# A change to a kernel

A Trainium2 kernel in raw Bass. Each change is traced through the code before it is run; then its result is given, and at the end why.

## The inputs

From the reference program:

~~~python
kernel_name = 'mk_seq_preln_d1_jaxref_r2_fc97ed'
_drawn_inputs = setup_inputs
def setup_inputs(seed: int=0):
    np.random.seed(seed)
    _w = jnp.asarray
    def _L0_attn_setup():
        import jax, jax.numpy as jnp
        import numpy as np
        EPS = 1e-08
        def unit_projection(x):
            f = jnp.fft.fft(x)
            f = f / (jnp.abs(f) + EPS)
            return jnp.fft.ifft(f).real
        def bind(a, b):
            return jnp.fft.ifft(jnp.fft.fft(a) * jnp.fft.fft(b)).real
        def unbind(s, a):
            return jnp.fft.ifft(jnp.fft.fft(s) * jnp.conj(jnp.fft.fft(a))).real
        key = jax.random.key(seed)
        B, S, D = (4, 2048, 512)
        ks = jax.random.split(key, 7)
        scale = 1.0 / np.sqrt(D)
        x = jax.random.normal(ks[0], (B, S, D), dtype=jnp.float32)
        Wq = jax.random.uniform(ks[1], (D, D), jnp.float32, -scale, scale)
        bq = jax.random.uniform(ks[2], (D,), jnp.float32, -scale, scale)
        Wk = jax.random.uniform(ks[3], (D, D), jnp.float32, -scale, scale)
        bk = jax.random.uniform(ks[4], (D,), jnp.float32, -scale, scale)
        Wv = jax.random.uniform(ks[5], (D, D), jnp.float32, -scale, scale)
        bv = jax.random.uniform(ks[6], (D,), jnp.float32, -scale, scale)
        return {'x': x, 'Wq': Wq, 'bq': bq, 'Wk': Wk, 'bk': bk, 'Wv': Wv, 'bv': bv}
    _L0_attn_in = _L0_attn_setup()
    def _L0_ffn_setup():
        import jax, jax.numpy as jnp
        import numpy as np
        DIM = 512
        DEPTH = 7
        PAR = 8
        N_NODES = 2 ** (DEPTH + 1) - 1
        WIDTH = PAR * N_NODES
        key = jax.random.key(seed)
        k1, k2, k3, k4 = jax.random.split(key, 4)
        init_k = float(np.sqrt(1.0 / DIM))
        init_k2 = float(np.sqrt(1.0 / ((DEPTH + 1) * PAR)))
        oldx = jax.random.normal(k1, (4, 1024, DIM), dtype=jnp.float32)
        W_in = jax.random.uniform(k2, (WIDTH, DIM), jnp.float32, -init_k, init_k)
        b_in = jax.random.uniform(k3, (WIDTH,), jnp.float32, -init_k, init_k)
        W_out = jax.random.uniform(k4, (DIM, WIDTH), jnp.float32, -init_k2, init_k2)
        return {'oldx': oldx, 'W_in': W_in, 'b_in': b_in, 'W_out': W_out}
    _L0_ffn_in = _L0_ffn_setup()
    _d = {'L0_attn_x': _L0_attn_in['x'], 'L0_attn_Wq': _L0_attn_in['Wq'], 'L0_attn_bq': _L0_attn_in['bq'], 'L0_attn_Wk': _L0_attn_in['Wk'], 'L0_attn_bk': _L0_attn_in['bk'], 'L0_attn_Wv': _L0_attn_in['Wv'], 'L0_attn_bv': _L0_attn_in['bv'], 'L0_ffn_W_in': _L0_ffn_in['W_in'], 'L0_ffn_b_in': _L0_ffn_in['b_in'], 'L0_ffn_W_out': _L0_ffn_in['W_out']}
    _x0 = _d['L0_attn_x']
    _d['L0_attn_x'] = jax.random.normal(jax.random.fold_in(jax.random.key(seed), 1), (2, 4096, 512), dtype=_x0.dtype)
    del _x0
    return _d
def setup_inputs(seed=0):
    import zlib
    import numpy as np
    out = dict(_drawn_inputs(seed))
    spreads = {}
    factors = {'L0_ffn_b_in': 5.354}
    for name, (base, spread) in spreads.items():
        noise = np.random.default_rng([zlib.crc32(name.encode()), seed]).standard_normal(out[name].shape)
        drawn = base * np.exp(spread * noise) if base else spread * noise
        out[name] = jnp.asarray(drawn.astype(out[name].dtype))
    for name, factor in factors.items():
        out[name] = (out[name] * factor).astype(out[name].dtype)
    return out
~~~

## The kernel

This version passes the check below. Parts that the changes do not touch are left out, as marked.

~~~python
from contextlib import ExitStack
import concourse.bass as bass
from concourse import mybir
P = 128
D = 512
KT = D // P
SEQ = 4096
TOK = 8192
T = 256
J = T // P
NB = TOK // T
SEQ_BLOCKS = SEQ // T
TREES = 8
NODES = 255
INNER = 127
WIDTH = TREES * 2 * P
HB = D // 2
NCOS = HB + 1
MIRRORED = list(range(NCOS)) + list(range(D - 1, NCOS - 1, -1))
ALU = mybir.AluOpType
ACT = mybir.ActivationFunctionType
F32 = mybir.dt.float32
F16 = mybir.dt.float16
I32 = mybir.dt.int32
AX_X = mybir.AxisListType.X
RMAX = bass.bass_isa.ReduceOp.max
X_SCALE = 2.0 ** 11
LN_EPS = 1e-5
UNIT_EPS = 1e-8
ONE_EXP = 1 << 23
TOP = 14
A_DOWN = 2.0 ** -10
TABLE_SCALE = 2.0 ** 14
IDFT_SCALE = 2.0 / D / TABLE_SCALE
Q, K, V, G_IN, G_OUT = range(5)
GROUPS = 5
SCALE_ORDER = (Q, G_IN, K, G_OUT, V)
TURN_Q, TURN_K, TURN_V, TURN_IN, TURN_OUT = (SCALE_ORDER.index(g) + 1 for g in (Q, K, V, G_IN, G_OUT))
PIECES = 4
PEEK_KEPT = 34
ARENA = 24064
class Pieces:
    count = 0
def build(nc, x, wq, wk, wv, b_qkv, w_in_t, b_in_t, w_out_t, dft, table_hi, table_lo, table_sp, ln_eps_d, ident_d, path_d,
          flags, keep_d, out):
    with ExitStack() as ctx:
        def sb(name, shape, dt=F32):
            return ctx.enter_context(nc.sbuf_tensor(name, shape, dt))
        def sem(name):
            return ctx.enter_context(nc.semaphore(name))
        wf_hi = sb("wf_hi", [P, 3, KT, D], F16)
        wf_lo = sb("wf_lo", [P, 3, KT, D], F16)
        win_mem = sb("win_mem", [P, KT * WIDTH])
        wout_mem = sb("wout_mem", [P, 2 * TREES * D])
        half = KT * WIDTH // 2
        win_hi = win_mem[:, 0:half].bitcast(F16).rearrange("p (k w) -> p k w", k=KT)
        win_lo = win_mem[:, half:].bitcast(F16).rearrange("p (k w) -> p k w", k=KT)
        wout_hi = wout_mem[:, 0:half].bitcast(F16).rearrange("p (m d) -> p m d", d=D)
# ... lines 59 to 64 left out
        flag = sb("flag", [P, 2])
        keep = sb("keep", [P, NB + 1])
        bias_f = sb("bias_f", [P, KT, 3])
        bias_im0 = sb("bias_im0", [P, 3])
        bias_in = sb("bias_in", [P, 2, TREES])
        thr = sb("thr", [P, TREES])
        eps_s = sb("eps_s", [P, 3])
        eps_sp = sb("eps_sp", [96, 1])
        ln_eps = sb("ln_eps", [P, 1])
        s_logit = sb("s_logit", [P, 1])
        s_act = sb("s_act", [P, 1])
        s_out = sb("s_out", [P, 1])
# ... lines 77 to 79 left out
        sc = sb("sc", [P, GROUPS])
        inv = sb("inv", [P, GROUPS])
        arena = sb("arena", [P, ARENA])
# ... lines 83 to 97 left out
        xr = take(J * D).rearrange("p (j d) -> p j d", j=J)
# ... lines 99 to 128 left out
        dft_s = ffn_mem[:, 0:2048].rearrange("p (k f) -> p k f", k=KT)
        wnat_s = ffn_mem[:, 2048:8192].rearrange("p (x k d) -> p x k d", x=3, k=KT)
        wout_s = ffn_mem
        peek_s = arena[:, 0:2 * TREES * D // 2]
        wf_s = arena[:, 4096:4096 + 3 * KT * D].rearrange("p (x k f) -> p x k f", x=3, k=KT)
        win_s = wout_mem[:, :]
        b_nat = sb("b_nat", [P, KT, 3])
        fb_s = sb("fb_s", [P, KT, 3])
        bank_a = [ctx.enter_context(nc.psum_tensor(f"bank_a{n}", [P, D], F32)) for n in range(3)]
        bank_b = [ctx.enter_context(nc.psum_tensor(f"bank_b{n}", [P, D], F32)) for n in range(2)]
        bank_c = [ctx.enter_context(nc.psum_tensor(f"bank_c{n}", [P, D], F32)) for n in range(3)]
        const_in = sem("const_in")
# ... lines 141 to 143 left out
        win_in = sem("win_in")
        peek_in = sem("peek_in")
        peek_abs = sem("peek_abs")
        wout_in = sem("wout_in")
        cleared = sem("cleared")
        fw_full = sem("fw_full")
        fw_copied = sem("fw_copied")
        fb_full = sem("fb_full")
        fb_copied = sem("fb_copied")
        scanned = sem("scanned")
        peak_kept = sem("peak_kept")
        grp_max = sem("grp_max")
        grp_all = sem("grp_all")
        grp_step = sem("grp_step")
        scaled = sem("scaled")
        consts_done = sem("consts_done")
        wf_hi_done = sem("wf_hi_done")
        wf_lo_done = sem("wf_lo_done")
# ... lines 162 to 224 left out
        def steps(eng, step):
            step(-1, False, True, True)
            step(0, True, True, True)
            with eng.Fori(1, NB - 2) as i:
                step(i, True, True, True)
            step(NB - 2, True, True, False)
            step(NB - 1, True, False, False)
        def chunks(flat):
            w = flat.shape[1] // PIECES
            return [flat[:, c * w:(c + 1) * w] for c in range(PIECES)]
        N_CONST = 7
        block = ctx.enter_context(nc.Block())
        @block.sync
        def _(sp):
            sp.dma_start(dft_s, dft.rearrange("(k p) f -> p k f", p=P)).then_inc(dft_in, 16)
            sp.dma_start(b_nat[:, :, :], b_qkv).then_inc(dft_in, 16)
            sp.dma_start(wnat_s[:, Q], wq.rearrange("(k p) d -> p k d", p=P)).then_inc(proj_in[Q], 16)
            sp.dma_start(ident[:, :], ident_d).then_inc(ident_in, 16)
            sp.dma_start(xa, x_v[0]).then_inc(x_loaded, 16)
            sp.dma_start(wnat_s[:, K], wk.rearrange("(k p) d -> p k d", p=P)).then_inc(proj_in[K], 16)
            sp.dma_start(wnat_s[:, V], wv.rearrange("(k p) d -> p k d", p=P)).then_inc(proj_in[V], 16)
            sp.dma_start(win_s.rearrange("p (k w) -> p k w", k=KT),
                         w_in_t.rearrange("(k p) w -> p k w", p=P)).then_inc(win_in, 16)
            sp.dma_start(bias_in[:, :, :], b_in_t.rearrange("p (c t) -> p c t", c=2)).then_inc(win_in, 16)
            sp.dma_start(path[:, :], path_d).then_inc(const_in, 16)
            sp.dma_start(flag[:, :], flags).then_inc(const_in, 16)
            sp.dma_start(keep[:, :], keep_d).then_inc(const_in, 16)
            sp.dma_start(tab_hi[:, :, :], table_hi.rearrange("(k p) n -> p k n", p=P)).then_inc(const_in, 16)
            sp.dma_start(tab_lo[:, :, :], table_lo.rearrange("(k p) n -> p k n", p=P)).then_inc(const_in, 16)
            sp.dma_start(tab_sp[:, :], table_sp).then_inc(const_in, 16)
            sp.dma_start(ln_eps[:, :], ln_eps_d).then_inc(const_in, 16)
            w_out_v = w_out_t.rearrange("(m p) d -> p m d", p=P)
            for h in range(2):
                if h:
                    sp.wait_ge(peak_kept, PEEK_KEPT)
                sp.dma_start(peek_s.rearrange("p (m d) -> p m d", d=D),
                             w_out_v[:, h * TREES:(h + 1) * TREES, :]).then_inc(peek_in, 16)
            sp.wait_ge(fw_full, 3 * KT)
            sp.wait_ge(fb_full, 1)
            sp.dma_start(wout_s.rearrange("p (m d) -> p m d", d=D), w_out_v).then_inc(wout_in, 16)
            def held(value):
                return value if isinstance(value, int) else sp.snap(sp.to_reg(value))
            def step(i, ffn, attn, nxt):
                n = i + 1
                normalised, copied, loaded = held(J * (n + 1)), held(16 * (n + 1)), held(16 * (n + 1))
                residual, first, second = held(J * i + J), held(J * i + 1), held(J * i + 2)
                if attn:
                    sp.wait_ge(consts_done, 1)
                    if ffn:
                        sp.wait_ge(x1_ready, residual)
                    sp.wait_ge(x_loaded, loaded)
                    sp.dma_start(xr, xa).then_inc(xr_ready, 16)
                if nxt:
                    sp.wait_ge(consts_done, 1)
                    sp.wait_ge(ln1_done, normalised)
                    sp.wait_ge(xr_ready, copied)
                    sp.dma_start(xa, x_v[n + 1]).then_inc(x_loaded, 16)
                if ffn:
                    for j, have in enumerate((first, second)):
                        sp.wait_ge(consts_done, 1)
                        sp.wait_ge(y_ready, have)
                        sp.dma_start(out_v[i][:, j, :], y[:, j, :]).then_inc(y_stored, 16)
            steps(sp, step)
            sp.wait_ge(y_stored, 16 * J * NB)
# ... lines 289 to 439 left out
        def _(act):
            def std(n, mv, rs, have, done):
                act.wait_ge(have, J * (n + 1))
                act.activation(rs[:, :], mv[:, :, 1], ACT.Sqrt, bias=ln_eps[:, 0:1],
                               scale=X_SCALE ** -2).then_inc(done, 1)
            def high(bank, dst, full, count, done):
                act.wait_ge(full, count)
                act.activation(dst, bank[:, :].rearrange("p (k t) -> p k t", k=2), ACT.Copy).then_inc(done, 1)
# ... lines 448 to 467 left out
            def root(n, q):
                act.wait_ge(ss_ready, 3 * n + q + 1)
                act.activation(mag[:, q], mag[:, q], ACT.Sqrt).then_inc(root_ready, 1)
# ... lines 471 to 478 left out
            def act_high(i, t):
                act.wait_ge(masked_ready, TREES * i + t + 1)
                act.activation(a_hi[:, 2 * t:2 * t + 2, :],
                               masked[:, t % 2, :].rearrange("p (c t) -> p c t", c=2), ACT.Copy,
                               scale=s_act[:, 0:1]).then_inc(a_hi_ready, 1)
            def fold_copy(g):
                act.wait_ge(fw_full, g + 1)
                act.activation(wf_s[:, g // KT, g % KT, :], bank_c[g % 3][:, :], ACT.Copy).then_inc(fw_copied, 1)
            def weight_high(src, dst, g, turn, done):
                act.wait_ge(scaled, turn)
                act.activation(dst, src, ACT.Copy, scale=sc[:, g:g + 1]).then_inc(done, 1)
            def projection_high(q, turn):
                weight_high(wf_s[:, q].rearrange("p k f -> p (k f)"), wf_hi[:, q].rearrange("p k f -> p (k f)"),
                            q, turn, wf_hi_done)
            def win_high(c):
                weight_high(chunks(win_s)[c], chunks(win_hi.rearrange("p k w -> p (k w)"))[c], G_IN, TURN_IN,
                            win_hi_done)
            def wout_high(c):
                if c == 0:
                    act.wait_ge(win_hi_done, PIECES)
                    act.wait_ge(win_lo_done, PIECES)
                    act.wait_ge(wout_in, 16)
                weight_high(chunks(wout_s)[c], chunks(wout_hi.rearrange("p m d -> p (m d)"))[c], G_OUT, TURN_OUT,
                            wout_hi_done)
            fold_copy(0)
            act.wait_ge(const_in, 16 * N_CONST)
            std(0, mv1, rs1, ln1_mv, ln1_std)
            for g in (1, 2, 3, 4):
                fold_copy(g)
            for h in range(2):
                high(bank_b[h], xt_hi[:, 2 * h:2 * h + 2, :], t1_full, h + 1, xt_hi_ready)
            fold_copy(5)
            projection_high(Q, TURN_Q)
            for g, h in ((6, 0), (7, 1)):
                fold_copy(g)
                act.wait_ge(peek_in, 16 * (h + 1))
                act.activation(peek_s, peek_s, ACT.Abs).then_inc(peek_abs, 1)
            for g in (8, 9):
                fold_copy(g)
            projection_high(K, TURN_K)
            fold_copy(10)
            win_high(0)
            win_high(1)
            fold_copy(11)
            win_high(2)
            projection_high(V, TURN_V)
            win_high(3)
            act.wait_ge(consts_done, 1)
            act.wait_ge(wf_lo_done, 3)
            def step(i, ffn, attn, nxt):
                n = i + 1
                if ffn:
                    std(i, mv2, rs2, ln2_mv, ln2_std)
                if attn:
                    evac_re(n, Q)
                    evac_im(n, Q)
                    square(n, Q)
                    evac_re(n, K)
                    root(n, Q)
                    evac_im(n, K)
                    square(n, K)
                if ffn:
                    if isinstance(i, int) and i == 0:
                        act.wait_ge(wout_lo_done, PIECES)
                    for h in range(2):
                        high(bank_c[h], x2t_hi[:, 2 * h:2 * h + 2, :], t2_full, 2 * i + 1 + h, x2t_hi_ready)
                if nxt:
                    std(n + 1, mv1, rs1, ln1_mv, ln1_std)
                if attn:
                    evac_re(n, V)
                    root(n, K)
                    evac_im(n, V)
                    square(n, V)
                    act.activation(sp_den[:, :], sp_raw[:, :], ACT.Abs).then_inc(sp_abs_ready, 1)
                    root(n, V)
                    if not ffn:
                        for c in range(PIECES):
                            wout_high(c)
                if ffn:
                    for t in range(TREES):
                        silu(i, t)
                        if t:
                            act_high(i, t - 1)
                    act_high(i, TREES - 1)
                if nxt:
                    for h in range(2):
                        high(bank_c[h], xt_hi[:, 2 * h:2 * h + 2, :], t1_full, 2 * n + 3 + h, xt_hi_ready)
                if attn:
                    act.wait_ge(z_sum, n + 1)
                    act.activation(z_hi[:, 0:2, :], prod[:, 0], ACT.Copy).then_inc(z_hi_ready, 1)
                    act.activation(z_hi[:, 2:4, :], prod[:, 2], ACT.Copy).then_inc(z_hi_ready, 1)
            steps(act, step)
        @block.gpsimd
        def _(pool):
            pool.memset(mx[:, :, :, :], 0.0).then_inc(cleared, 1)
            pool.memset(sp_raw[:, :], 1.0)
            pool.memset(zero[:, :], 0.0)
            pool.memset(carry[:, :], 0.0)
            pool.memset(sp_carry[:, :], 0.0).then_inc(cleared, 1)
            for turn, g in enumerate(SCALE_ORDER):
                pool.wait_ge(grp_max, turn + 1)
                pool.partition_all_reduce(mxa[:, g:g + 1], mxp[:, g:g + 1], P, RMAX).then_inc(grp_all, 1)
            def sum_squares(n, q):
                pool.wait_ge(sq_ready, 3 * n + q + 1)
                pool.tensor_tensor(mag[:, q].rearrange("p c t -> p (c t)"), sq[:, 0:2].rearrange("p c t -> p (c t)"), sq[:, 2:4].rearrange("p c t -> p (c t)"), ALU.add).then_inc(ss_ready, 1)
            def add_eps(n, q):
                pool.wait_ge(consts_done, 1)
                pool.wait_ge(root_ready, 3 * n + q + 1)
                pool.tensor_scalar(mag[:, q], mag[:, q], eps_s[:, q:q + 1], 1.0, ALU.add, ALU.mult).then_inc(den_ready, 1)
            def step(i, ffn, attn, nxt):
                n = i + 1
                if attn:
                    for q in (Q, K):
                        sum_squares(n, q)
                        add_eps(n, q)
                    pool.wait_ge(rinv_ready, 6 * n + 2)
                    pool.tensor_tensor(raw[:, Q, 0:2], raw[:, Q, 0:2], mag[:, Q], ALU.mult)
                    pool.tensor_tensor(raw[:, Q, 2:4], raw[:, Q, 2:4], mag[:, Q], ALU.mult).then_inc(q_hat_ready, 1)
                    sum_squares(n, V)
                    add_eps(n, V)
                    pool.wait_ge(hat_ready, 2 * n + 2)
                    kr, ki, vr, vi = raw[:, K, 0:2], raw[:, K, 2:4], raw[:, V, 0:2], raw[:, V, 2:4]
                    if not isinstance(n, int) or n:
                        pool.wait_ge(z_hi_ready, 2 * n)
                        pool.wait_ge(z_lo_ready, n)
                    pool.tensor_tensor(prod[:, 0], kr, vr, ALU.mult)
                    pool.tensor_tensor(prod[:, 1], ki, vi, ALU.mult)
                    pool.tensor_tensor(prod[:, 2], kr, vi, ALU.mult)
                    pool.tensor_tensor(prod[:, 3], ki, vr, ALU.mult).then_inc(bound, 1)
                    pool.wait_ge(cum_ready, n + 1)
                    pool.wait_ge(q_hat_ready, n + 1)
                    qr, qi, sr, si = raw[:, Q, 0:2], raw[:, Q, 2:4], cum[:, 0:2], cum[:, 2:4]
                    pool.tensor_tensor(prod[:, 0], sr, qr, ALU.mult)
                    pool.tensor_tensor(prod[:, 1], si, qi, ALU.mult)
                    pool.tensor_tensor(prod[:, 2], si, qr, ALU.mult)
                    pool.tensor_tensor(prod[:, 3], sr, qi, ALU.mult).then_inc(z_prod, 1)
                    pool.wait_ge(z_prod, n + 1)
                    pool.tensor_tensor(prod[:, 0], prod[:, 0], prod[:, 1], ALU.add)
                    pool.tensor_tensor(prod[:, 2], prod[:, 2], prod[:, 3], ALU.subtract).then_inc(z_sum, 1)
                    pool.wait_ge(z_hi_ready, 2 * n + 1)
                    pool.wait_ge(z_sum, n + 1)
                    pool.tensor_tensor(z_lo[:, 0:2], prod[:, 0], z_hi[:, 0:2], ALU.subtract)
                    pool.wait_ge(z_hi_ready, 2 * n + 2)
                    pool.tensor_tensor(z_lo[:, 2:4], prod[:, 2], z_hi[:, 2:4], ALU.subtract).then_inc(z_lo_ready, 1)
            steps(pool, step)
        @block.vector
        def _(dve):
# ... lines 626 to 641 left out
            def low(bank, hi, lo, have, count, done):
                dve.wait_ge(have, count)
                dve.tensor_tensor(lo, bank[:, :].rearrange("p (k t) -> p k t", k=2), hi,
                                  ALU.subtract).then_inc(done, 1)
            def inverse(n, q, h):
                dve.wait_ge(den_ready, 3 * n + q + 1)
                dve.reciprocal(mag[:, q, h], mag[:, q, h]).then_inc(rinv_ready, 1)
# ... lines 649 to 665 left out
            def running_sum(n):
                dve.wait_ge(bound, n + 1)
                if not isinstance(n, int) or n:
                    dve.wait_ge(carry_ready, 2 * n)
                for c in range(2):
                    dve.tensor_tensor_scan(cum[:, c, :], prod[:, 0, c], prod[:, 1, c], carry[:, c:c + 1],
                                           ALU.add, ALU.subtract)
                for c in range(2):
                    ins = dve.tensor_tensor_scan(cum[:, 2 + c, :], prod[:, 2, c], prod[:, 3, c],
                                                 carry[:, 2 + c:3 + c], ALU.add, ALU.add)
                ins.then_inc(cum_ready, 1)
                dve.wait_ge(sp_kv_ready, n + 1)
                dve.tensor_tensor_scan(sp_cum[:, :], sp_kv[:, :], zero[:, :], sp_carry[0:1, 0:1],
                                       ALU.add, ALU.add).then_inc(sp_cum_ready, 1)
                dve.wait_ge(cum_ready, n + 1)
                dve.wait_ge(sp_cum_ready, n + 1)
                kp = keep[:, bass.ds(n + 1, 1)]
                dve.tensor_scalar(carry[:, :], cum[:, :, T - 1], kp, None, ALU.mult).then_inc(carry_ready, 1)
                dve.tensor_scalar(sp_carry[:, :], sp_cum[:, T - 1:T], keep[0:1, bass.ds(n + 1, 1)], None,
                                  ALU.mult).then_inc(carry_ready, 1)
            def special_product(n):
                dve.tensor_tensor(sp_z[:, :], sp_cum[:, :], sp_hat[:, Q, :], ALU.mult).then_inc(sp_z_ready, 1)
                dve.wait_ge(sp_z_ready, n + 1)
                dve.tensor_scalar(sp_z_hi[:, :], sp_z[:, :], 1.0, None, ALU.mult).then_inc(sp_z_hi_ready, 1)
                dve.wait_ge(sp_z_hi_ready, n + 1)
                dve.tensor_tensor(sp_z_lo[:, :], sp_z[:, :], sp_z_hi[:, :], ALU.subtract).then_inc(sp_z_lo_ready, 1)
# ... lines 692 to 722 left out
            def result(i, j, bank):
                dve.wait_ge(out_full, J * i + j + 1)
                if not isinstance(i, int) or i:
                    dve.wait_ge(y_stored, 16 * (J * i - 1 + j) if j else 16 * J * i)
                dve.scalar_tensor_tensor(out=y[:, j, :], in0=bank[:, :], scalar=s_out[:, 0:1], in1=x1[:, j, :],
                                         op0=ALU.mult, op1=ALU.add).then_inc(y_ready, 1)
            pieces = Pieces()
            def peak(data0, data1, g, column, signed=True):
                n = data0.shape[-1]
                for least, op in enumerate((ALU.max, ALU.min) if signed else (ALU.max,)):
                    if pieces.count:
                        dve.wait_ge(peak_kept, pieces.count)
                    dve.tensor_tensor_scan(scan_out[:, 0:n], data0, data1, 0.0, op, op).then_inc(scanned, 1)
                    dve.wait_ge(scanned, pieces.count + 1)
                    dve.tensor_scalar(mx[:, g, least, column:column + 1], scan_out[:, n - 1:n],
                                      -1.0 if least else 1.0, None, ALU.mult).then_inc(peak_kept, 1)
                    pieces.count += 1
            def peak_of(flat, g, column, signed=True):
                n = flat.shape[1] // 2
                peak(flat[:, 0:n], flat[:, n:], g, column, signed)
            def fold_peak(g):
                dve.wait_ge(fw_copied, g + 1)
                peak_of(wf_s[:, g // KT, g % KT, :], g // KT, g % KT)
            def scale_group(g):
                turn = SCALE_ORDER.index(g)
                dve.wait_ge(peak_kept, pieces.count)
                dve.tensor_reduce(mxp[:, g:g + 1], mx[:, g, :, :].rearrange("p s c -> p (s c)"), AX_X, ALU.max).then_inc(grp_max, 1)
                dve.wait_ge(grp_all, turn + 1)
                e = mxa[:, g:g + 1].bitcast(I32)
                dve.tensor_scalar(e, e, 0x7F800000, None, ALU.bitwise_and).then_inc(grp_step, 1)
                dve.wait_ge(grp_step, 2 * turn + 1)
                dve.tensor_scalar(e, e, float(30 * ONE_EXP), None, ALU.max).then_inc(grp_step, 1)
                dve.wait_ge(grp_step, 2 * turn + 2)
                dve.tensor_scalar(inv[:, g:g + 1].bitcast(I32), e, -float(TOP * ONE_EXP), None, ALU.add)
                dve.tensor_scalar(sc[:, g:g + 1].bitcast(I32), e, -1.0, float((254 + TOP) * ONE_EXP), ALU.mult,
                                  ALU.add).then_inc(scaled, 1)
            def weight_low(src, hi, lo, g, have, count, done):
                dve.wait_ge(have, count)
                dve.wait_ge(scaled, SCALE_ORDER.index(g) + 1)
                dve.scalar_tensor_tensor(out=lo, in0=src, scalar=sc[:, g:g + 1], in1=hi, op0=ALU.mult,
                                         op1=ALU.subtract).then_inc(done, 1)
            def projection_low(q):
                weight_low(wf_s[:, q], wf_hi[:, q], wf_lo[:, q], q, wf_hi_done, q + 1, wf_lo_done)
            def win_low(c):
                weight_low(chunks(win_s)[c], chunks(win_hi.rearrange("p k w -> p (k w)"))[c],
                           chunks(win_lo.rearrange("p k w -> p (k w)"))[c], G_IN, win_hi_done, c + 1, win_lo_done)
            def wout_low(c):
                weight_low(chunks(wout_s)[c], chunks(wout_hi.rearrange("p m d -> p (m d)"))[c],
                           chunks(wout_lo.rearrange("p m d -> p (m d)"))[c], G_OUT, wout_hi_done, c + 1,
                           wout_lo_done)
            dve.wait_ge(fb_full, 1)
            dve.tensor_copy(fb_s[:, :, :].rearrange("p k x -> p (k x)"), bank_a[0][:, 0:3 * KT]).then_inc(fb_copied, 1)
            dve.wait_ge(fb_copied, 1)
            dve.wait_ge(cleared, 2)
            for q in (Q, K, V):
                peak(fb_s[:, 0:2, q], fb_s[:, 2:4, q], q, KT)
            fold_peak(0)
# ... lines 780 to 787 left out
                low(bank_b[h], xt_hi[:, 2 * h:2 * h + 2, :], xt_lo[:, 2 * h:2 * h + 2, :], xt_hi_ready, h + 1, xt_lo_ready)
            fold_peak(5)
            projection_low(Q)
            dve.wait_ge(win_in, 16 * 2)
            for c, piece in enumerate(chunks(win_s)):
                peak_of(piece, G_IN, c)
            peak(bias_in[:, 0, :], bias_in[:, 1, :], G_IN, PIECES)
            scale_group(G_IN)
            fold_peak(6)
            fold_peak(7)
            scale_group(K)
            for h in range(2):
                dve.wait_ge(peek_abs, h + 1)
                for c in range(2):
                    peak_of(peek_s[:, c * 2048:(c + 1) * 2048], G_OUT, 2 * h + c, signed=False)
                assert h or pieces.count == PEEK_KEPT
            scale_group(G_OUT)
            fold_peak(8)
            projection_low(K)
            fold_peak(9)
            fold_peak(10)
            win_low(0)
            win_low(1)
            fold_peak(11)
            scale_group(V)
            win_low(2)
            projection_low(V)
            dve.wait_ge(const_in, 16 * N_CONST)
            dve.wait_ge(scaled, GROUPS)
            for q in (Q, K, V):
                dve.tensor_scalar(bias_f[:, :, q], fb_s[:, :, q], sc[:, q:q + 1], X_SCALE, ALU.mult, ALU.mult)
                dve.tensor_scalar(eps_sp[32 * q:32 * q + 32, :], sc[32 * q:32 * q + 32, q:q + 1],
                                  UNIT_EPS * X_SCALE, None, ALU.mult)
            dve.tensor_scalar(thr[:, :], bias_in[:, 0, :], sc[:, G_IN:G_IN + 1], -X_SCALE, ALU.mult,
                              ALU.mult).then_inc(grp_step, 1)
            dve.tensor_scalar(s_out[:, :], inv[:, G_IN:G_IN + 1], inv[:, G_OUT:G_OUT + 1], 1.0 / A_DOWN, ALU.mult,
                              ALU.mult)
            dve.tensor_scalar(s_logit[:, :], inv[:, G_IN:G_IN + 1], 1.0 / X_SCALE, None, ALU.mult)
            dve.tensor_scalar(s_act[:, :], sc[:, G_IN:G_IN + 1], A_DOWN, None, ALU.mult)
            dve.tensor_scalar(eps_s[:, :], sc[:, 0:3], UNIT_EPS * X_SCALE, None, ALU.mult)
            dve.wait_ge(grp_step, 2 * GROUPS + 1)
            dve.tensor_scalar(thr[:, :], thr[:, :], flag[:, 1:2], None, ALU.subtract)
            dve.tensor_scalar(bias_im0[:, :], bias_f[:, 2, :], flag[:, 0:1], None, ALU.mult).then_inc(consts_done, 1)
            win_low(3)
            def step(i, ffn, attn, nxt):
                n = i + 1
                between = {0: lambda: inverse(n, K, 0), 1: lambda: inverse(n, K, 1), 2: lambda: scale(n, K),
                           3: lambda: inverse(n, V, 0), 5: lambda: inverse(n, V, 1), 7: lambda: scale(n, V)}
                if ffn:
                    if not isinstance(i, int) or i:
                        dve.wait_ge(y_ready, J * i)
                    for j in range(J):
                        dve.wait_ge(idft_full, J * i + j + 1)
                        dve.wait_ge(xr_ready, 16 * (i + 1))
                        residual(i, j)
                    dve.wait_ge(x1_ready, J * i + J)
                    stats(i, x1, st2, mv2, ln2_stat, ln2_mv)
                    normalise(i, x1, xn2, mv2, rs2, ln2_std, ln2_rstd, ln2_done)
                if nxt:
                    dve.wait_ge(x_loaded, 16 * (n + 2))
                    stats(n + 1, xa, st1, mv1, ln1_stat, ln1_mv)
                if attn:
                    for h in range(2):
                        inverse(n, Q, h)
                if ffn:
                    for h in range(2):
                        low(bank_c[h], x2t_hi[:, 2 * h:2 * h + 2, :], x2t_lo[:, 2 * h:2 * h + 2, :], x2t_hi_ready,
                            2 * i + 1 + h, x2t_lo_ready)
                if nxt:
                    normalise(n + 1, xa, xn1, mv1, rs1, ln1_std, ln1_rstd, ln1_done)
                for t in range(TREES):
                    if ffn:
                        decide(i, t)
                        if t >= 1:
                            mask(i, t - 1)
                        if t >= 2:
                            act_low(i, t - 2)
                    if attn and t in between:
                        between[t]()
                if ffn:
                    mask(i, TREES - 1)
                    act_low(i, TREES - 2)
                    act_low(i, TREES - 1)
                if nxt:
                    for h in range(2):
                        low(bank_c[h], xt_hi[:, 2 * h:2 * h + 2, :], xt_lo[:, 2 * h:2 * h + 2, :], xt_hi_ready,
                            2 * n + 3 + h, xt_lo_ready)
                if attn:
                    special_inverse(n)
                    special_unit(n)
                    if not ffn:
                        for c in (0, 1):
                            wout_low(c)
                    running_sum(n)
                    if not ffn:
                        for c in (2, 3):
                            wout_low(c)
                    special_product(n)
                if ffn:
                    result(i, 0, bank_c[2])
                    result(i, 1, bank_b[0])
            steps(dve, step)
def constants():
# ... lines 891 to 919 left out
    keep = np.ones((P, NB + 1), np.float32)
    keep[:, ::SEQ_BLOCKS] = 0.0
    return {"dft": fwd.astype(np.float32), "table_hi": hi, "table_lo": lo, "table_sp": special,
            "ln_eps": np.full((P, 1), LN_EPS * X_SCALE ** -2, np.float32),
            "ident": np.eye(P, dtype=np.float32), "path": path, "flags": flags, "keep": keep}
def kernel(L0_attn_x, L0_attn_Wq, L0_attn_bq, L0_attn_Wk, L0_attn_bk, L0_attn_Wv, L0_attn_bv, L0_ffn_W_in,
           L0_ffn_b_in, L0_ffn_W_out):
# ... lines 927 to 932 left out
        return np.insert(w, INNER, 0, axis=-1)
# ... lines 934 to 939 left out
        "b_qkv": np.ascontiguousarray(np.stack([tile_columns(b) for b in (L0_attn_bq, L0_attn_bk, L0_attn_bv)], 2)),
# ... lines 941 to 947 left out
    aps = [nc.dram_tensor(f"in_{name}", a.shape, mybir.dt.from_np(a.dtype), kind="ExternalInput").ap()
           for name, a in arrays.items()]
    out = nc.dram_tensor("out", (TOK, D), F32, kind="ExternalOutput").ap()
# ... lines 951 to 956 left out
~~~

## The check

Each version is built for the chip and then run in the instruction-level simulator with its race detector on. The run must end, and the outputs must be finite and agree with the reference within bounds. A version can fail by a data race, a semaphore race, a deadlock, NaN or inf, wrong values, a read of memory that it has not written, or a refusal by the build. The simulator fills memory that was never written with NaN and refuses most reads of bytes that still belong to an earlier tile. The race detector takes semaphore waits and drains, with what follows from them, as order. Queue order serves between TensorE's matmuls and transposes, except in the row-tile case below; on another engine it does not order a compute instruction's write after an earlier compute instruction's read, whatever the distance. It also counts as data races, when nothing orders them, two engines on one PSUM bank and 32-partition quadrant, reads included; two matmuls from different row tiles of one tiling mode into one bank and quadrant; and two Pool instructions in which different Q7 cores both read or both write the same 16 partitions, the cores being counted from each operand's start partition. A wait on an engine's compute instruction covers its earlier compute instructions. Most reads of SBUF or PSUM bytes last written under another tensor's name are refused, padding included.

## Change 1, to the kernel above

~~~diff
--- before.py
+++ after.py
@@ -34,14 +34,14 @@
 IDFT_SCALE = 2.0 / D / TABLE_SCALE
 Q, K, V, G_IN, G_OUT = range(5)
 GROUPS = 5
-SCALE_ORDER = (Q, G_IN, K, G_OUT, V)
-TURN_Q, TURN_K, TURN_V, TURN_IN, TURN_OUT = (SCALE_ORDER.index(g) + 1 for g in (Q, K, V, G_IN, G_OUT))
 PIECES = 4
-PEEK_KEPT = 34
+FOLD_KEPT = [6 + g + 1 for g in range(7)] + [15, 17, 19, 24, 28]
+WIN_KEPT = [14, 16, 18, 20]
+PEEK_KEPT = 27
 ARENA = 24064
 class Pieces:
     count = 0
-def build(nc, x, wq, wk, wv, b_qkv, w_in_t, b_in_t, w_out_t, dft, table_hi, table_lo, table_sp, ln_eps_d, ident_d, path_d,
+def build(nc, x, wq, wk, wv, b_qkv, w_in_t, b_in_t, w_out_t, dft, table_hi, table_lo, table_sp, ident_d, path_d,
           flags, keep_d, out):
     with ExitStack() as ctx:
         def sb(name, shape, dt=F32):
@@ -129,7 +129,9 @@
         dft_s = ffn_mem[:, 0:2048].rearrange("p (k f) -> p k f", k=KT)
         wnat_s = ffn_mem[:, 2048:8192].rearrange("p (x k d) -> p x k d", x=3, k=KT)
         wout_s = ffn_mem
-        peek_s = arena[:, 0:2 * TREES * D // 2]
+        peek_s = win_mem[:, :]
+        fold_abs = xr.rearrange("p j d -> p (j d)")
+        win_abs = arena[:, 0:4096]
         wf_s = arena[:, 4096:4096 + 3 * KT * D].rearrange("p (x k f) -> p x k f", x=3, k=KT)
         win_s = wout_mem[:, :]
         b_nat = sb("b_nat", [P, KT, 3])
@@ -148,6 +150,10 @@
         cleared = sem("cleared")
         fw_full = sem("fw_full")
         fw_copied = sem("fw_copied")
+        fold_abs_ready = sem("fold_abs_ready")
+        win_abs_ready = sem("win_abs_ready")
+        biases_scaled = sem("biases_scaled")
+        ffn_consts_done = sem("ffn_consts_done")
         fb_full = sem("fb_full")
         fb_copied = sem("fb_copied")
         scanned = sem("scanned")
@@ -232,7 +238,7 @@
         def chunks(flat):
             w = flat.shape[1] // PIECES
             return [flat[:, c * w:(c + 1) * w] for c in range(PIECES)]
-        N_CONST = 7
+        N_CONST = 6
         block = ctx.enter_context(nc.Block())
         @block.sync
         def _(sp):
@@ -252,13 +258,8 @@
             sp.dma_start(tab_hi[:, :, :], table_hi.rearrange("(k p) n -> p k n", p=P)).then_inc(const_in, 16)
             sp.dma_start(tab_lo[:, :, :], table_lo.rearrange("(k p) n -> p k n", p=P)).then_inc(const_in, 16)
             sp.dma_start(tab_sp[:, :], table_sp).then_inc(const_in, 16)
-            sp.dma_start(ln_eps[:, :], ln_eps_d).then_inc(const_in, 16)
             w_out_v = w_out_t.rearrange("(m p) d -> p m d", p=P)
-            for h in range(2):
-                if h:
-                    sp.wait_ge(peak_kept, PEEK_KEPT)
-                sp.dma_start(peek_s.rearrange("p (m d) -> p m d", d=D),
-                             w_out_v[:, h * TREES:(h + 1) * TREES, :]).then_inc(peek_in, 16)
+            sp.dma_start(peek_s.rearrange("p (m d) -> p m d", d=D), w_out_v).then_inc(peek_in, 16)
             sp.wait_ge(fw_full, 3 * KT)
             sp.wait_ge(fb_full, 1)
             sp.dma_start(wout_s.rearrange("p (m d) -> p m d", d=D), w_out_v).then_inc(wout_in, 16)
@@ -482,47 +483,65 @@
                                masked[:, t % 2, :].rearrange("p (c t) -> p c t", c=2), ACT.Copy,
                                scale=s_act[:, 0:1]).then_inc(a_hi_ready, 1)
             def fold_copy(g):
-                act.wait_ge(fw_full, g + 1)
                 act.activation(wf_s[:, g // KT, g % KT, :], bank_c[g % 3][:, :], ACT.Copy).then_inc(fw_copied, 1)
-            def weight_high(src, dst, g, turn, done):
-                act.wait_ge(scaled, turn)
+            def weight_high(src, dst, g, done):
+                act.wait_ge(scaled, g + 1)
                 act.activation(dst, src, ACT.Copy, scale=sc[:, g:g + 1]).then_inc(done, 1)
-            def projection_high(q, turn):
+            def projection_high(q):
                 weight_high(wf_s[:, q].rearrange("p k f -> p (k f)"), wf_hi[:, q].rearrange("p k f -> p (k f)"),
-                            q, turn, wf_hi_done)
+                            q, wf_hi_done)
             def win_high(c):
-                weight_high(chunks(win_s)[c], chunks(win_hi.rearrange("p k w -> p (k w)"))[c], G_IN, TURN_IN,
+                if c == 0:
+                    act.wait_ge(peak_kept, PEEK_KEPT)
+                weight_high(chunks(win_s)[c], chunks(win_hi.rearrange("p k w -> p (k w)"))[c], G_IN,
                             win_hi_done)
             def wout_high(c):
                 if c == 0:
                     act.wait_ge(win_hi_done, PIECES)
                     act.wait_ge(win_lo_done, PIECES)
                     act.wait_ge(wout_in, 16)
-                weight_high(chunks(wout_s)[c], chunks(wout_hi.rearrange("p m d -> p (m d)"))[c], G_OUT, TURN_OUT,
+                weight_high(chunks(wout_s)[c], chunks(wout_hi.rearrange("p m d -> p (m d)"))[c], G_OUT,
                             wout_hi_done)
-            fold_copy(0)
-            act.wait_ge(const_in, 16 * N_CONST)
+            def fold_magnitude(g):
+                if g >= 2:
+                    act.wait_ge(peak_kept, FOLD_KEPT[g - 2])
+                act.activation(fold_abs[:, (g % 2) * D:(g % 2 + 1) * D], bank_c[g % 3][:, :],
+                               ACT.Abs).then_inc(fold_abs_ready, 1)
+            def fold_tile(g):
+                act.wait_ge(fw_full, g + 1)
+                fold_magnitude(g)
+                fold_copy(g)
+            def win_magnitude(c):
+                if c == 0:
+                    act.wait_ge(peak_kept, FOLD_KEPT[5])
+                    act.wait_ge(win_in, 16 * 2)
+                if c >= 2:
+                    act.wait_ge(peak_kept, WIN_KEPT[c - 2])
+                act.activation(win_abs[:, (c % 2) * 2048:(c % 2 + 1) * 2048], chunks(win_s)[c], ACT.Abs).then_inc(win_abs_ready, 1)
+            def peek_magnitude(c):
+                act.wait_ge(peek_in, 16)
+                act.activation(chunks(peek_s)[c], chunks(peek_s)[c], ACT.Abs).then_inc(peek_abs, 1)
+            fold_tile(0)
+            act.wait_ge(cleared, 2)
             std(0, mv1, rs1, ln1_mv, ln1_std)
             for g in (1, 2, 3, 4):
-                fold_copy(g)
+                fold_tile(g)
             for h in range(2):
                 high(bank_b[h], xt_hi[:, 2 * h:2 * h + 2, :], t1_full, h + 1, xt_hi_ready)
-            fold_copy(5)
-            projection_high(Q, TURN_Q)
-            for g, h in ((6, 0), (7, 1)):
-                fold_copy(g)
-                act.wait_ge(peek_in, 16 * (h + 1))
-                act.activation(peek_s, peek_s, ACT.Abs).then_inc(peek_abs, 1)
-            for g in (8, 9):
-                fold_copy(g)
-            projection_high(K, TURN_K)
-            fold_copy(10)
+            fold_tile(5)
+            projection_high(Q)
+            for g, c in ((6, 0), (7, 1), (8, 2), (9, 3)):
+                fold_tile(g)
+                win_magnitude(c)
+            projection_high(K)
+            peek_magnitude(0)
+            fold_tile(10)
+            for c in (1, 2, 3):
+                peek_magnitude(c)
+            fold_tile(11)
+            projection_high(V)
             win_high(0)
             win_high(1)
-            fold_copy(11)
-            win_high(2)
-            projection_high(V, TURN_V)
-            win_high(3)
             act.wait_ge(consts_done, 1)
             act.wait_ge(wf_lo_done, 3)
             def step(i, ffn, attn, nxt):
@@ -540,6 +559,7 @@
                 if ffn:
                     if isinstance(i, int) and i == 0:
                         act.wait_ge(wout_lo_done, PIECES)
+                        act.wait_ge(ffn_consts_done, 1)
                     for h in range(2):
                         high(bank_c[h], x2t_hi[:, 2 * h:2 * h + 2, :], t2_full, 2 * i + 1 + h, x2t_hi_ready)
                 if nxt:
@@ -552,6 +572,8 @@
                     act.activation(sp_den[:, :], sp_raw[:, :], ACT.Abs).then_inc(sp_abs_ready, 1)
                     root(n, V)
                     if not ffn:
+                        for c in (2, 3):
+                            win_high(c)
                         for c in range(PIECES):
                             wout_high(c)
                 if ffn:
@@ -571,12 +593,13 @@
         @block.gpsimd
         def _(pool):
             pool.memset(mx[:, :, :, :], 0.0).then_inc(cleared, 1)
+            pool.memset(ln_eps[:, :], LN_EPS * X_SCALE ** -2).then_inc(cleared, 1)
             pool.memset(sp_raw[:, :], 1.0)
             pool.memset(zero[:, :], 0.0)
             pool.memset(carry[:, :], 0.0)
             pool.memset(sp_carry[:, :], 0.0).then_inc(cleared, 1)
-            for turn, g in enumerate(SCALE_ORDER):
-                pool.wait_ge(grp_max, turn + 1)
+            for g in range(GROUPS):
+                pool.wait_ge(grp_max, g + 1)
                 pool.partition_all_reduce(mxa[:, g:g + 1], mxp[:, g:g + 1], P, RMAX).then_inc(grp_all, 1)
             def sum_squares(n, q):
                 pool.wait_ge(sq_ready, 3 * n + q + 1)
@@ -737,28 +760,36 @@
                     dve.tensor_scalar(mx[:, g, least, column:column + 1], scan_out[:, n - 1:n],
                                       -1.0 if least else 1.0, None, ALU.mult).then_inc(peak_kept, 1)
                     pieces.count += 1
-            def peak_of(flat, g, column, signed=True):
+            def peak_of(flat, g, column):
                 n = flat.shape[1] // 2
-                peak(flat[:, 0:n], flat[:, n:], g, column, signed)
+                peak(flat[:, 0:n], flat[:, n:], g, column, signed=False)
             def fold_peak(g):
-                dve.wait_ge(fw_copied, g + 1)
-                peak_of(wf_s[:, g // KT, g % KT, :], g // KT, g % KT)
+                dve.wait_ge(fold_abs_ready, g + 1)
+                peak_of(fold_abs[:, (g % 2) * D:(g % 2 + 1) * D], g // KT, g % KT)
+                assert pieces.count == FOLD_KEPT[g]
+            def win_peak(c):
+                dve.wait_ge(win_abs_ready, c + 1)
+                peak_of(win_abs[:, (c % 2) * 2048:(c % 2 + 1) * 2048], G_IN, c)
+                assert pieces.count == WIN_KEPT[c]
+            def peek_peak(c):
+                dve.wait_ge(peek_abs, c + 1)
+                peak_of(chunks(peek_s)[c], G_OUT, c)
+                assert c < PIECES - 1 or pieces.count == PEEK_KEPT
             def scale_group(g):
-                turn = SCALE_ORDER.index(g)
                 dve.wait_ge(peak_kept, pieces.count)
                 dve.tensor_reduce(mxp[:, g:g + 1], mx[:, g, :, :].rearrange("p s c -> p (s c)"), AX_X, ALU.max).then_inc(grp_max, 1)
-                dve.wait_ge(grp_all, turn + 1)
+                dve.wait_ge(grp_all, g + 1)
                 e = mxa[:, g:g + 1].bitcast(I32)
                 dve.tensor_scalar(e, e, 0x7F800000, None, ALU.bitwise_and).then_inc(grp_step, 1)
-                dve.wait_ge(grp_step, 2 * turn + 1)
+                dve.wait_ge(grp_step, 2 * g + 1)
                 dve.tensor_scalar(e, e, float(30 * ONE_EXP), None, ALU.max).then_inc(grp_step, 1)
-                dve.wait_ge(grp_step, 2 * turn + 2)
+                dve.wait_ge(grp_step, 2 * g + 2)
                 dve.tensor_scalar(inv[:, g:g + 1].bitcast(I32), e, -float(TOP * ONE_EXP), None, ALU.add)
                 dve.tensor_scalar(sc[:, g:g + 1].bitcast(I32), e, -1.0, float((254 + TOP) * ONE_EXP), ALU.mult,
                                   ALU.add).then_inc(scaled, 1)
             def weight_low(src, hi, lo, g, have, count, done):
                 dve.wait_ge(have, count)
-                dve.wait_ge(scaled, SCALE_ORDER.index(g) + 1)
+                dve.wait_ge(scaled, g + 1)
                 dve.scalar_tensor_tensor(out=lo, in0=src, scalar=sc[:, g:g + 1], in1=hi, op0=ALU.mult,
                                          op1=ALU.subtract).then_inc(done, 1)
             def projection_low(q):
@@ -773,7 +804,7 @@
             dve.wait_ge(fb_full, 1)
             dve.tensor_copy(fb_s[:, :, :].rearrange("p k x -> p (k x)"), bank_a[0][:, 0:3 * KT]).then_inc(fb_copied, 1)
             dve.wait_ge(fb_copied, 1)
-            dve.wait_ge(cleared, 2)
+            dve.wait_ge(cleared, 1)
             for q in (Q, K, V):
                 peak(fb_s[:, 0:2, q], fb_s[:, 2:4, q], q, KT)
             fold_peak(0)
@@ -788,47 +819,43 @@
                 low(bank_b[h], xt_hi[:, 2 * h:2 * h + 2, :], xt_lo[:, 2 * h:2 * h + 2, :], xt_hi_ready, h + 1, xt_lo_ready)
             fold_peak(5)
             projection_low(Q)
-            dve.wait_ge(win_in, 16 * 2)
-            for c, piece in enumerate(chunks(win_s)):
-                peak_of(piece, G_IN, c)
+            for c, g in enumerate((6, 7, 8, 9)):
+                fold_peak(g)
+                if g == 7:
+                    scale_group(K)
+                win_peak(c)
             peak(bias_in[:, 0, :], bias_in[:, 1, :], G_IN, PIECES)
-            scale_group(G_IN)
-            fold_peak(6)
-            fold_peak(7)
-            scale_group(K)
-            for h in range(2):
-                dve.wait_ge(peek_abs, h + 1)
-                for c in range(2):
-                    peak_of(peek_s[:, c * 2048:(c + 1) * 2048], G_OUT, 2 * h + c, signed=False)
-                assert h or pieces.count == PEEK_KEPT
-            scale_group(G_OUT)
-            fold_peak(8)
             projection_low(K)
-            fold_peak(9)
+            peek_peak(0)
             fold_peak(10)
-            win_low(0)
-            win_low(1)
+            for c in (1, 2, 3):
+                peek_peak(c)
             fold_peak(11)
             scale_group(V)
-            win_low(2)
             projection_low(V)
             dve.wait_ge(const_in, 16 * N_CONST)
-            dve.wait_ge(scaled, GROUPS)
             for q in (Q, K, V):
-                dve.tensor_scalar(bias_f[:, :, q], fb_s[:, :, q], sc[:, q:q + 1], X_SCALE, ALU.mult, ALU.mult)
+                dve.wait_ge(scaled, q + 1)
+                ins = dve.tensor_scalar(bias_f[:, :, q], fb_s[:, :, q], sc[:, q:q + 1], X_SCALE, ALU.mult, ALU.mult)
                 dve.tensor_scalar(eps_sp[32 * q:32 * q + 32, :], sc[32 * q:32 * q + 32, q:q + 1],
                                   UNIT_EPS * X_SCALE, None, ALU.mult)
+            ins.then_inc(biases_scaled, 1)
+            dve.tensor_scalar(eps_s[:, :], sc[:, 0:3], UNIT_EPS * X_SCALE, None, ALU.mult)
+            dve.wait_ge(biases_scaled, 1)
+            dve.tensor_scalar(bias_im0[:, :], bias_f[:, 2, :], flag[:, 0:1], None, ALU.mult).then_inc(consts_done, 1)
+            scale_group(G_IN)
+            scale_group(G_OUT)
+            dve.wait_ge(scaled, GROUPS)
             dve.tensor_scalar(thr[:, :], bias_in[:, 0, :], sc[:, G_IN:G_IN + 1], -X_SCALE, ALU.mult,
-                              ALU.mult).then_inc(grp_step, 1)
+                              ALU.mult).then_inc(biases_scaled, 1)
             dve.tensor_scalar(s_out[:, :], inv[:, G_IN:G_IN + 1], inv[:, G_OUT:G_OUT + 1], 1.0 / A_DOWN, ALU.mult,
                               ALU.mult)
             dve.tensor_scalar(s_logit[:, :], inv[:, G_IN:G_IN + 1], 1.0 / X_SCALE, None, ALU.mult)
             dve.tensor_scalar(s_act[:, :], sc[:, G_IN:G_IN + 1], A_DOWN, None, ALU.mult)
-            dve.tensor_scalar(eps_s[:, :], sc[:, 0:3], UNIT_EPS * X_SCALE, None, ALU.mult)
-            dve.wait_ge(grp_step, 2 * GROUPS + 1)
-            dve.tensor_scalar(thr[:, :], thr[:, :], flag[:, 1:2], None, ALU.subtract)
-            dve.tensor_scalar(bias_im0[:, :], bias_f[:, 2, :], flag[:, 0:1], None, ALU.mult).then_inc(consts_done, 1)
-            win_low(3)
+            dve.wait_ge(biases_scaled, 2)
+            dve.tensor_scalar(thr[:, :], thr[:, :], flag[:, 1:2], None, ALU.subtract).then_inc(ffn_consts_done, 1)
+            win_low(0)
+            win_low(1)
             def step(i, ffn, attn, nxt):
                 n = i + 1
                 between = {0: lambda: inverse(n, K, 0), 1: lambda: inverse(n, K, 1), 2: lambda: scale(n, K),
@@ -876,13 +903,13 @@
                     special_inverse(n)
                     special_unit(n)
                     if not ffn:
-                        for c in (0, 1):
+                        for c in (2, 3):
+                            win_low(c)
+                    running_sum(n)
+                    special_product(n)
+                    if not ffn:
+                        for c in range(PIECES):
                             wout_low(c)
-                    running_sum(n)
-                    if not ffn:
-                        for c in (2, 3):
-                            wout_low(c)
-                    special_product(n)
                 if ffn:
                     result(i, 0, bank_c[2])
                     result(i, 1, bank_b[0])
@@ -920,7 +947,6 @@
     keep = np.ones((P, NB + 1), np.float32)
     keep[:, ::SEQ_BLOCKS] = 0.0
     return {"dft": fwd.astype(np.float32), "table_hi": hi, "table_lo": lo, "table_sp": special,
-            "ln_eps": np.full((P, 1), LN_EPS * X_SCALE ** -2, np.float32),
             "ident": np.eye(P, dtype=np.float32), "path": path, "flags": flags, "keep": keep}
 def kernel(L0_attn_x, L0_attn_Wq, L0_attn_bq, L0_attn_Wk, L0_attn_bk, L0_attn_Wv, L0_attn_bv, L0_ffn_W_in,
            L0_ffn_b_in, L0_ffn_W_out):
~~~

### Trace

1. Hunks in order.
- Constants: `SCALE_ORDER` is dropped; `FOLD_KEPT`, `WIN_KEPT` and `PEEK_KEPT = 27` appear. The `ln_eps_d` input goes.
- `peek_s` moves to `win_mem`; `fold_abs` views `xr`; `win_abs` is `arena[:, 0:4096]`. Four semaphores are new.
- Sync: `N_CONST = 6`, and one DMA fills `peek_s`.
- Scalar prologue: Abs copies of fold tiles and of `win_s`, four peek chunks, `win_high(0)` and `win_high(1)`. `win_high(2)` and `win_high(3)` move into step -1, ahead of `wout_high`.
- Pool: `ln_eps` memset with an increment of `cleared`; groups reduced in plain order.
- Vector prologue: unsigned peaks on Abs data, `consts_done` earlier, `ffn_consts_done` new, `win_low(0)` and `win_low(1)`.
- Vector step -1: `win_low(2)`, `win_low(3)` before `running_sum`; all `wout_low` after `special_product`.

2. Do the peak counts match? Three signed bias peaks give 6. Folds 0..5 give 7..12 and fold 6 gives 13. Then win 0 is 14, fold 7 is 15, win 1 is 16, fold 8 is 17, win 2 is 18, fold 9 is 19, win 3 is 20. The signed `bias_in` peak gives 22, peek 0 gives 23, fold 10 gives 24, peeks 1..3 give 27, fold 11 gives 28. All three constants agree.

3. Are the Abs buffers reused safely? `fold_magnitude(g)` waits for `FOLD_KEPT[g - 2]`; g=2 waits 7, g=8 waits 13, g=11 waits 19. Each is the kept count after the previous reader of that half. `win_magnitude(2)` waits 14 and `win_magnitude(3)` waits 16. Whether `xr` lies clear of `win_abs` and `wf_s` depends on the omitted `take` calls, so it stays undecided.

4. Is `peek_s` in `win_mem` released before the split? It is 8192 words, the size of `win_mem`. `win_high(0)` waits `peak_kept` 27, after the last peek scan. `win_low(c)` waits `win_hi_done`, which follows that wait, so the low half is covered too.

5. Is `ln_eps` ready? Pool increments `cleared` at the `mx` memset (1), the `ln_eps` memset (2) and the `sp_carry` memset (3). ScalarE waits 2. VectorE waits 1 for `mx`; its later waits on `grp_all` come from Pool instructions after all memsets, which covers `zero` and `carry`. The const DMAs are path, flag, keep, two tables and `tab_sp`: six.

6. Does the prologue finish? `scale_group` runs in the order Q (omitted lines), K, V, G_IN, G_OUT, matching `grp_max` 1..5. ScalarE `projection_high(K)` waits `scaled` 2, set after fold 7. `projection_high(V)` waits 3, set after `fold_peak(11)`. `win_high(0)` waits 4; VectorE reaches `scale_group(G_IN)` after `projection_low(V)`, which needs only `wf_hi_done` 3. Then `win_high(0)`, `win_high(1)` and `win_low(0)`, `win_low(1)` leave `win_hi_done` = 2 and `win_lo_done` = 2. `xt_hi_ready` is 2 from the two prologue `high` calls. No loop is seen in the printed prologue.

7. Constants: `bias_im0` waits `biases_scaled` 1 and the second `thr` waits 2. ScalarE waits `ffn_consts_done` before `silu` in step 0. These close.

8. Step -1 is called as `step(-1, False, True, True)`: ffn False, attn True, nxt True, n = 0. ScalarE order: evacuations and roots for Q and K, `std(1, ...)`, the V work, `root(n, V)`, then `win_high(2)`, `win_high(3)`, `wout_high(0..3)`. Only after these comes `if nxt: high(bank_c[h], xt_hi..., t1_full, 2 * n + 3 + h, xt_hi_ready)`, the source of `xt_hi_ready` 3 and 4.

9. `wout_high(0)` executes `act.wait_ge(win_lo_done, PIECES)`, so it needs 4. The count is 2 after the prologue. Who supplies 3 and 4? `win_low(2)` and `win_low(3)` on VectorE, now inside `if attn: ... if not ffn:` of step -1.

10. Where does VectorE stand then? Its step -1 order is `stats(1)`, Q inverses, `normalise(1)`, the `between` work, then `if nxt: low(bank_c[h], xt_hi..., xt_hi_ready, 2 * n + 3 + h, xt_lo_ready)`. After that come `special_inverse`, `special_unit`, and then `win_low(2)`. `low` begins with `dve.wait_ge(have, count)`: h=0 needs `xt_hi_ready` >= 3, while it is 2.

11. Can anything else meet either wait? `win_lo_done` is incremented only through `win_low`, and its two missing calls sit behind VectorE's `low`. `xt_hi_ready` is incremented by the prologue `high` calls and the `nxt` ones, and the latter sit behind ScalarE's `wout_high(0)`. Each engine's waits block its own instruction stream. ScalarE waits for `win_low(3)`; VectorE waits for ScalarE's next `high`. The cycle closes on every schedule.

12. Did an order before the diff hide the same cycle? There `win_low(3)` stood in the VectorE prologue, so `win_lo_done` reached 4 before step -1 and `wout_high(0)` passed. The relocation of the two low pieces past the `nxt` `low` creates the cycle.

13. Another place: `wout_low(0..3)` now ends step -1 with no later self-wait, and step 0 begins with `residual`. If `x1` shares `ffn_mem`, its write follows unordered reads. The placement of `x1` is in omitted lines, and this point is behind the blocked waits anyway.

14. Weighing: the circular wait between `win_lo_done` >= 4 on ScalarE and `xt_hi_ready` >= 3 on VectorE is certain and comes in the first step. The arena overlaps of steps 3 and 13 are only possible. The forecast is a deadlock in step -1.

Verdict before the run: it deadlocks (chance of passing: 2 in 100).

### Result

The version failed with a data race.

~~~text
RaceCondition: Single-core race (core 0)
READ(arena) without proper synchronization with prior op WRITE(arena) which is Activation instruction #9, but this READ is only synchronized with Activation instructions through #8.
Prior Instruction I-2483 : ACT Activation out=[dt.float32@arena_set+5632:[[24064, 128], [1, 512]]] in=[dt.float32@bank_c0_set:[[512, 128], [1, 512]], 0, 1, 0] func=ActivationFunctionType.Copy  update:S[fw_copied]++1
Current Instruction I-2497 : ACT Activation wait:S[scaled]>=1 out=[dt.float16@wf_hi_set:[[6144, 128], [1, 2048]]] in=[dt.float32@arena_set+4096:[[24064, 128], [1, 2048]], 0, dt.float32@sc_set:[[5, 128], [1, 1]], 0] func=ActivationFunctionType.Copy  update:S[wf_hi_done]++1
~~~

## Trying a fix

The message's WRITE is `fold_copy(3)`: arena+5632 is `wf_s` offset 1536, tile 3, and it increments `fw_copied`. The READ is `projection_high(Q)`, over arena+4096 to +6144, after `scaled` >= 1. The old `fold_peak` waited for `fw_copied`, so `scaled` implied the copies. It now waits for `fold_abs_ready`, which `fold_magnitude(3)` raises just before the copy: Activation is covered through #8 and the copy is #9. K and V repeat this with tiles 7 and 11. A repair can make each projection wait for `fw_copied` at 4, 8, 12. Swapping copy and magnitude would raise `fw_copied` before the bank's second reader. Step 11's cycle is also real and lies behind this race, so `win_low(2)` and `win_low(3)` go ahead of `low`. Step 13's likely overlap gets a wait for `wout_lo_done`.

~~~diff
--- before.py
+++ after.py
@@ -489,4 +489,5 @@
                 act.activation(dst, src, ACT.Copy, scale=sc[:, g:g + 1]).then_inc(done, 1)
             def projection_high(q):
+                act.wait_ge(fw_copied, KT * (q + 1))
                 weight_high(wf_s[:, q].rearrange("p k f -> p (k f)"), wf_hi[:, q].rearrange("p k f -> p (k f)"),
                             q, wf_hi_done)
@@ -896,4 +897,7 @@
                     act_low(i, TREES - 2)
                     act_low(i, TREES - 1)
+                if attn and not ffn:
+                    for c in (2, 3):
+                        win_low(c)
                 if nxt:
                     for h in range(2):
@@ -903,7 +907,4 @@
                     special_inverse(n)
                     special_unit(n)
-                    if not ffn:
-                        for c in (2, 3):
-                            win_low(c)
                     running_sum(n)
                     special_product(n)
@@ -911,4 +912,5 @@
                         for c in range(PIECES):
                             wout_low(c)
+                        dve.wait_ge(wout_lo_done, PIECES)
                 if ffn:
                     result(i, 0, bank_c[2])
~~~

The copies precede each new `fw_copied` wait in ScalarE's own stream, so those waits end. `win_high(2)` and `win_high(3)` follow `root(n, V)`, which needs nothing behind VectorE's moved `win_low` calls; `win_lo_done` then reaches 4, and `wout_high` and the next `high` proceed. The last `wout_low` is waited for before `residual`. The remaining risk is in the left-out `take` calls, where `xr` may overlap another prologue buffer, and in unseen TensorE waits. Chance of passing: 77 in 100.

The patched version passed the check.

The run confirms that the patch as a whole passes; it was not run on a chip, and no hunk was run alone. "K and V repeat this" is wrong for K: `win_magnitude(3)` waits for `peak_kept` 16, behind `fold_copy(7)`. The patch cures Q and V; K's wait adds nothing. The wait for `wout_lo_done` rests on a guess about `x1`. Whether swapping copy and magnitude would do harm depends on TensorE's waits for `fw_copied`, which are in left-out lines. `win_low(2)` and `win_low(3)` no longer follow the `nxt` `low` calls.

## Why change 1 failed

The rule comes from the check and its message: a ScalarE read of `arena` must be ordered after the ScalarE write by a wait or an explicit drain, as queue order does not count there. Before the change, `fold_peak` waited on `fw_copied` and scanned `wf_s`, so `scaled` implied the copy.

On a chip the matter is not settled. The Trainium skill's VectorE page says the drain does not make a same-engine read-after-write safe, with stale reads measured on adjacent operations and gone after one intervening VectorE operation. Here six ScalarE activations lie between (tiles 4 and 5 and two `high` calls), so stale data is unlikely, but that shape is not measured.

The trace in hindsight. Step 6 left the gap, though its counts are right. It treated `projection_high(K)` waiting for `scaled` 2, and V for 3, as liveness only, and never asked whether `scaled` still covers the writes to `wf_s`. V has the same gap as Q, at tile 11, and there no activation lies between the copy and the read. K is covered, since `win_magnitude(3)` waits for `peak_kept` 16, which follows `win_magnitude(1)`, issued after `fold_copy(7)`.

Step 8 puts both roots before `std(1, ...)`; `root(n, K)` comes after it, which does not touch the cycle. Step 14 ranked the deadlock first, though Q's read comes in the prologue. The cycle of steps 8 to 11 recounts correctly: `win_lo_done` 2 against 4, `xt_hi_ready` 2 against 3. It was never seen in a run, as the race stopped the failing version earlier. The patched version removes it by placing `win_low(2)` and `win_low(3)` ahead of the `nxt` `low` calls. Step 13 stays open: the placement of `x1` is in omitted lines, and the patched version waits for `wout_lo_done` whether or not the two share memory.

To carry over. When a consumer's wait moves from one producer instruction to an earlier one on the same engine, recheck every later read or write that relied transitively on the old semaphore, including those by the producing engine itself.
